# A change to a kernel

A Trainium2 kernel in Tile for eight cores. Each change is traced through the code before it is run; then its result is given, and at the end why.

## The inputs

From the reference program:

~~~python
kernel_name = 'mk_macaron_d1_jaxref_r8_f65872'
~~~

The reference program's inputs, by name, type and shape, before any split over the cores:

~~~text
L0_attn_x: bfloat16 [16, 256, 128]
L0_attn_context: bfloat16 [2, 256, 96]
L0_attn_Wq: bfloat16 [128, 1024]
L0_attn_Wk: bfloat16 [96, 1024]
L0_attn_Wv: bfloat16 [96, 1024]
L0_attn_Wout: bfloat16 [1024, 128]
L0_attn_bout: bfloat16 [128]
L0_ffn_gate_w: bfloat16 [8, 128]
L0_ffn_gate_b: bfloat16 [8]
L0_ffn_expert_bias: bfloat16 [8]
L0_ffn_w1: bfloat16 [8, 128, 512]
L0_ffn_b1: bfloat16 [8, 512]
L0_ffn_w2: bfloat16 [8, 512, 128]
L0_ffn_b2: bfloat16 [8, 128]
~~~

## The kernel

This version passes the check below.

~~~python
from contextlib import ExitStack
from concourse import mybir
import concourse.masks as masks
F32 = mybir.dt.float32
BF16 = mybir.dt.bfloat16
ALU = mybir.AluOpType
ACT = mybir.ActivationFunctionType
AX = mybir.AxisListType
P = 128
D = 128
NCH = 4
NE = 8
NFF = 4
H = 8
NK = 4
C = 96
LOGIT_SCALE = 1.5 * (128 ** -0.5)
GROUPS = [(0, 1), (2, 3)]
VST = 130
LAST = {(1, 2), (3, 2), (5, 2), (7, 2)}
GV = 512 + NK * VST
CORES = ("core_a", "core_b", "hbm")
def input_shard_spec():
    return {
        "L0_attn_x": (CORES, None, None),
        "L0_attn_Wq": (None, CORES),
        "L0_attn_Wk": (None, CORES),
        "L0_attn_Wv": (None, CORES),
        "L0_attn_Wout": (CORES, None),
    }
def kernel(tc, ins, outs):
    nc = tc.nc
    g = lambda k: ins[k][tuple(slice(None) for _ in ins[k].shape)]
    out = outs[0]
    with ExitStack() as st:
        cp = st.enter_context(tc.sbuf_pool(name="const", bufs=1))
        wk = st.enter_context(tc.sbuf_pool(name="work", bufs=2))
        ps = st.enter_context(tc.psum_pool(name="ps", bufs=1))
        def big(shape, dt=F32):
            return ps.tile(shape, dt, name="big", tag="big", bufs=4)
        def yt(shape, dt=F32):
            return ps.tile(shape, dt, name="yt", tag="yt", bufs=2)
        def sm(shape, dt=F32):
            return ps.tile(shape, dt, name="sm", tag="sm", bufs=2)
        x_sb = cp.tile([P, NCH, D], BF16, name="x_sb")
        nc.sync.dma_start(out=x_sb[:], in_=g("L0_attn_x").flatten_outer_dims().rearrange("(p c) d -> p c d", c=NCH))
        w1s = cp.tile([P, NE, 512], BF16, name="w1s")
        w1r = cp.tile([P, NE, 512], BF16, name="w1r")
        w1 = cp.tile([P, NE, 512], BF16, name="w1")
        w2 = cp.tile([P, NE, NFF, D], BF16, name="w2")
        def load_w1(e, n):
            nc.sync.dma_start(out=w1s[1:P, e:e + n, :], in_=g("L0_ffn_w1")[e:e + n, 1:P].rearrange("e d f -> d e f"))
            nc.sync.dma_start(out=w1r[1:P, e:e + n, :], in_=g("L0_ffn_w1")[e:e + n, 0:1].rearrange("e d f -> d e f").broadcast_to([P - 1, n, 512]))
        def load_w2(e, n):
            nc.sync.dma_start(out=w2[:, e:e + n], in_=g("L0_ffn_w2")[e:e + n].rearrange("e (p j) d -> p e j d", j=NFF))
        gw = cp.tile([NE, D], BF16, name="gw")
        nc.scalar.dma_start(out=gw[:], in_=g("L0_ffn_gate_w"))
        nc.scalar.dma_start(out=w1s[0:1, :, :], in_=g("L0_ffn_b1")[None, :, :])
        load_w1(0, 1)
        ctx_n = cp.tile([P, NK, C], BF16, name="ctx_n")
        nc.sync.dma_start(out=ctx_n[:], in_=g("L0_attn_context").flatten_outer_dims().rearrange("(p k) c -> p k c", k=NK))
        wkk = cp.tile([C, D], BF16, name="wkk")
        nc.sync.dma_start(out=wkk[:], in_=g("L0_attn_Wk"))
        load_w2(0, 1)
        wq = cp.tile([P, D], BF16, name="wq")
        nc.sync.dma_start(out=wq[:], in_=g("L0_attn_Wq"))
        load_w1(1, 1)
        load_w2(1, 1)
        wv = cp.tile([C, D], BF16, name="wv")
        nc.sync.dma_start(out=wv[:], in_=g("L0_attn_Wv"))
        wo = cp.tile([P, D], BF16, name="wo")
        nc.sync.dma_start(out=wo[:], in_=g("L0_attn_Wout"))
        for e in (2, 4, 6):
            load_w1(e, 2)
            load_w2(e, 2)
        zer = cp.tile([P, P], BF16, name="zer")
        nc.vector.memset(zer[:], 0.0)
        pre = cp.tile([P, 4], BF16, name="pre")
        nc.scalar.activation(pre[:], zer[:, 0:4], ACT.Exp)
        mhalf = cp.tile([P, NCH], F32, name="mhalf")
        nc.vector.memset(mhalf[:], -0.5)
        ones = cp.tile([P, P], BF16, name="ones")
        nc.vector.memset(ones[:], 1.0)
        nc.vector.memset(w1r[0:1, 0:2, :], 0.0)
        gv = cp.tile([P, GV], BF16, name="gv")
        idb = cp.tile([P, P], BF16, name="idb")
        masks.make_identity(nc, idb[:])
        rank = cp.tile([P, NCH, NE], F32, name="rank")
        nc.gpsimd.iota(rank[:], pattern=[[0, NCH], [-1, NE]], base=NE, channel_multiplier=0, allow_small_or_imprecise_dtypes=True)
        nc.gpsimd.memset(gv[:, 512:].rearrange("p (k v) -> p k v", v=VST)[:, :, 128:130], 1.0)
        gb = cp.tile([P, 2, NE], BF16, name="gb")
        nc.gpsimd.dma_start(out=gb[:, 0, :], in_=g("L0_ffn_gate_b")[None, :].broadcast_to([P, NE]))
        nc.gpsimd.dma_start(out=gb[:, 1, :], in_=g("L0_ffn_expert_bias")[None, :].broadcast_to([P, NE]))
        bo = cp.tile([P, D], BF16, name="bo")
        b2 = cp.tile([NE, D], BF16, name="b2")
        wup = big([P, P])
        for _ in range(24):
            nc.tensor.matmul(wup[:], zer[:], zer[:], start=True, stop=True)
        gb32 = cp.tile([P, NE], F32, name="gb32")
        gwT = cp.tile([P, NE], BF16, name="gwT")
        sgw = cp.tile([P, NE], F32, name="sgw")
        every = cp.tile([P, 8, GV], BF16, name="every")
        def fold_w1(e):
            eng = nc.vector if e in (0, 1, 3) else nc.gpsimd
            eng.tensor_tensor(w1[:, e, :], w1s[:, e, :], w1r[:, e, :], ALU.subtract)
        class Phase:
            pass
        def norm_steps(S, one=False):
            n, cs, x = S.n, S.cs, S.x
            stats = wk.tile([P, n, 6], F32, name="stats")
            mv = wk.tile([P, n, 2], F32, name="mv")
            for i, c in enumerate(cs):
                nc.vector.bn_stats(stats[:, i, :], x[:, c, :])
            for i, c in enumerate(cs):
                nc.vector.bn_aggr(mv[:, i, :], stats[:, i, :])
            ve = wk.tile([P, n], F32, name="ve")
            nc.vector.tensor_scalar(ve[:], mv[:, :, 1], 1e-5, None, ALU.add)
            rs = wk.tile([P, n], F32, name="rs")
            nc.gpsimd.tensor_tensor(rs[:], ve[:], mhalf[:, 0:n], ALU.pow)
            S.mv, S.rs = mv, rs
            yield
            hi = wk.tile([P, n, D], BF16, name="hi")
            f = 1 if one else 0
            if one:
                nc.vector.memset(hi[:, :, 0:1], 1.0)
            for i, c in enumerate(cs):
                nc.vector.tensor_scalar(hi[:, i, f:], x[:, c, f:], mv[:, i, 0:1], rs[:, i:i + 1], ALU.subtract, ALU.mult)
            S.hi = hi
            yield
            S.hiT = wk.tile([P, n * P], BF16, name="hiT")
            t_p = sm([P, n * P], BF16)
            for i in range(n):
                nc.tensor.transpose(t_p[:, i * P:(i + 1) * P], hi[:, i, :], idb[:])
            nc.vector.tensor_copy(S.hiT[:], t_p[:])
            yield
        def pick(S, lg):
            n = S.n
            mx = wk.tile([P, n], F32, name="mx")
            nc.vector.tensor_reduce(mx[:], lg[:], op=ALU.max, axis=AX.X)
            wr = wk.tile([P, n, NE], F32, name="wr")
            for i in range(n):
                nc.vector.scalar_tensor_tensor(wr[:, i, :], lg[:, i, :], mx[:, i:i + 1], rank[:, i, :], ALU.is_ge, ALU.mult)
            wm = wk.tile([P, n], F32, name="wm")
            nc.vector.tensor_reduce(wm[:], wr[:], op=ALU.max, axis=AX.X)
            S.ohh = wk.tile([P, n, NE], F32, name="ohh")
            for i in range(n):
                nc.vector.tensor_scalar(S.ohh[:, i, :], wr[:, i, :], wm[:, i:i + 1], 0.5, ALU.is_equal, ALU.mult)
            S.ohb = wk.tile([P, n, NE], BF16, name="ohb")
            nc.gpsimd.tensor_copy(S.ohb[:], S.ohh[:])
        def gate_raw(S):
            n, cs, x = S.n, S.cs, S.x
            t_p = sm([P, n * P], BF16)
            for i, c in enumerate(cs):
                nc.tensor.transpose(t_p[:, i * P:(i + 1) * P], x[:, c, :], idb[:])
            xT = wk.tile([P, n * P], BF16, name="loT")
            nc.scalar.copy(xT[:], t_p[:])
            yield
            lg_p = sm([P, n, NE])
            for i in range(n):
                nc.tensor.matmul(lg_p[:, i, :], xT[:, i * P:(i + 1) * P], gwT[:], start=True, stop=True)
            nm = wk.tile([P, n], F32, name="nm")
            nc.vector.tensor_scalar(nm[:], S.mv[:, :, 0], -1.0, None, ALU.mult)
            lg = wk.tile([P, n, NE], F32, name="lg")
            for i in range(n):
                nc.vector.scalar_tensor_tensor(lg[:, i, :], sgw[:], nm[:, i:i + 1], lg_p[:, i, :], ALU.mult, ALU.add)
            for i in range(n):
                nc.vector.scalar_tensor_tensor(lg[:, i, :], lg[:, i, :], S.rs[:, i:i + 1], gb32[:], ALU.mult, ALU.add)
            yield
            pick(S, lg)
            yield
        def gate_split(S):
            n, cs, x = S.n, S.cs, S.x
            xn = wk.tile([P, n, D], F32, name="xn")
            for i, c in enumerate(cs):
                nc.gpsimd.tensor_scalar(xn[:, i, :], x[:, c, :], S.mv[:, i, 0:1], S.rs[:, i:i + 1], ALU.subtract, ALU.mult)
            lo = wk.tile([P, n, D], BF16, name="lo")
            nc.gpsimd.tensor_tensor(lo[:], xn[:], S.hi[:], ALU.subtract)
            yield
            yield
            t_p = sm([P, n * P], BF16)
            for i in range(n):
                nc.tensor.transpose(t_p[:, i * P:(i + 1) * P], lo[:, i, :], idb[:])
            loT = wk.tile([P, n * P], BF16, name="loT")
            nc.vector.tensor_copy(loT[:], t_p[:])
            yield
            lg_p = sm([P, n, NE])
            for i in range(n):
                sl = slice(i * P, (i + 1) * P)
                nc.tensor.matmul(lg_p[:, i, :], S.hiT[:, sl], gwT[:], start=True, stop=False)
                nc.tensor.matmul(lg_p[:, i, :], loT[:, sl], gwT[:], start=False, stop=True)
            nc.vector.memset(S.hiT[0:1, :], 1.0)
            lg = wk.tile([P, n, NE], F32, name="lg")
            nc.vector.tensor_tensor(lg[:], lg_p[:], gb32[:, None, :].broadcast_to([P, n, NE]), ALU.add)
            yield
            pick(S, lg)
            yield
        def ffn_phase(x, cs, acc, raw=False, final=None, dve=()):
            S = Phase()
            S.x, S.cs, S.n, S.acc = x, cs, len(cs), acc
            n, N = S.n, S.n * P
            def pro():
                yield from norm_steps(S, one=raw)
                yield from (gate_raw(S) if raw else gate_split(S))
            def bias():
                ot_p = sm([NE, N], BF16)
                for i in range(n):
                    nc.tensor.transpose(ot_p[:, i * P:(i + 1) * P], S.ohb[:, i, :], idb[:])
                ohT = wk.tile([NE, N], BF16, name="ohT")
                nc.scalar.copy(ohT[:], ot_p[:])
                b_p = sm([P, n, D])
                for i in range(n):
                    nc.tensor.matmul(b_p[:, i, :], ohT[:, i * P:(i + 1) * P], b2[:], start=True, stop=True)
                a = acc[:, cs[0]:cs[-1] + 1, :]
                nc.vector.tensor_tensor(a, a, b_p[:], ALU.add)
            def head(e):
                hs = wk.tile([P, NFF, N], BF16, name="hs", bufs=3)
                for jj in range(0, NFF, 2):
                    h_p = big([P, 2, N])
                    for j in (jj, jj + 1):
                        nc.tensor.matmul(h_p[:, j - jj, :], w1[:, e, :].rearrange("d (p j) -> d j p", j=NFF)[:, j, :], S.hiT[:], start=True, stop=True)
                    if (e, jj) in dve:
                        nc.vector.tensor_scalar(hs[:, jj:jj + 2, :], h_p[:], 0.0, None, ALU.max)
                    else:
                        nc.scalar.activation(hs[:, jj:jj + 2, :], h_p[:], ACT.Relu)
                return hs
            def tail(e, hs):
                y_p = yt([P, n, D])
                for i in range(n):
                    for j in range(NFF):
                        nc.tensor.matmul(y_p[:, i, :], hs[:, j, i * P:(i + 1) * P], w2[:, e, j, :], start=(j == 0), stop=(j == NFF - 1))
                for i, c in enumerate(cs):
                    src = x if e == 0 else acc
                    dst = final[:, i * D:(i + 1) * D] if (final is not None and e == NE - 1) else acc[:, c, :]
                    nc.vector.scalar_tensor_tensor(dst, y_p[:, i, :], S.ohh[:, i, e:e + 1], src[:, c, :], ALU.mult, ALU.add)
                if e == 4:
                    bias()
            return pro(), head, tail
        def attn_phase(x, cs, acc):
            S = Phase()
            S.x, S.cs, S.n, S.acc = x, cs, len(cs), acc
            n, N = S.n, S.n * P
            def pro():
                a = slice(cs[0], cs[-1] + 1)
                yield from norm_steps(S)
                nc.gpsimd.tensor_tensor(acc[:, a, :], x[:, a, :], bo[:, None, :].broadcast_to([P, n, D]), ALU.add)
            def head(h):
                ex = wk.tile([P, NK, N], BF16, name="ex", bufs=3)
                for kk in range(0, NK, 2):
                    s_p = big([P, 2, N])
                    for k in (kk, kk + 1):
                        nc.tensor.matmul(s_p[:, k - kk, :], every[:, h, k * P:(k + 1) * P], S.hiT[:], start=True, stop=True)
                    nc.scalar.activation(ex[:, kk:kk + 2, :], s_p[:], ACT.Exp, scale=LOGIT_SCALE)
                return ex
            def tail(h, ex):
                o_p = yt([P, n, 256])
                for i in range(n):
                    for k in range(NK):
                        nc.tensor.matmul(o_p[:, i, 0:129], ex[:, k, i * P:(i + 1) * P], every[:, h, 512 + k * VST:512 + k * VST + 129], start=(k == 0), stop=(k == NK - 1))
                rc = wk.tile([P, n, 1], F32, name="rc")
                nc.vector.reciprocal(rc[:], o_p[:, :, 128:129])
                for i, c in enumerate(cs):
                    nc.vector.scalar_tensor_tensor(acc[:, c, :], o_p[:, i, 0:128], rc[:, i, :], acc[:, c, :], ALU.mult, ALU.add)
            return pro(), head, tail
        def prep():
            t_p = sm([C, NK, P], BF16)
            for k in range(NK):
                nc.tensor.transpose(t_p[:, k, :], ctx_n[:, k, :], idb[:])
            ctxT = cp.tile([C, NK * P], BF16, name="ctxT")
            nc.scalar.copy(ctxT[:], t_p[:].rearrange("c k p -> c (k p)"))
            q_p = sm([P, P], BF16)
            nc.tensor.transpose(q_p[:], wq[:], idb[:])
            wqT = cp.tile([P, P], BF16, name="wqT")
            nc.scalar.copy(wqT[:], q_p[:])
            k_p = big([P, 512])
            nc.tensor.matmul(k_p[:], wkk[:], ctxT[:], start=True, stop=True)
            kT = cp.tile([P, 512], BF16, name="kT")
            nc.scalar.copy(kT[:], k_p[:])
            yield
            nc.vector.tensor_tensor(gb32[:], gb[:, 0, :], gb[:, 1, :], ALU.add)
            g_p = sm([P, NE], BF16)
            nc.tensor.transpose(g_p[:], gw[:], idb[:NE, :NE])
            nc.vector.tensor_copy(gwT[:], g_p[:])
            yield
            s_p = sm([P, NE])
            nc.tensor.matmul(s_p[:], ones[:], gwT[:], start=True, stop=True)
            nc.vector.tensor_copy(sgw[:], s_p[:])
            gg_p = big([P, 512])
            nc.tensor.matmul(gg_p[:], wqT[:], kT[:], start=True, stop=True)
            nc.scalar.copy(gv[:, 0:512], gg_p[:])
            yield
            v_p = big([P, 512])
            nc.tensor.matmul(v_p[:], wv[:], ctxT[:], start=True, stop=True)
            vT = cp.tile([P, 512], BF16, name="vT")
            nc.scalar.copy(vT[:], v_p[:])
            yield
            vo_p = big([P, NK, D])
            for k in range(NK):
                nc.tensor.matmul(vo_p[:, k, :], vT[:, k * P:(k + 1) * P], wo[:], start=True, stop=True)
            nc.vector.tensor_copy(gv[:, 512:].rearrange("p (k v) -> p k v", v=VST)[:, :, 0:128], vo_p[:])
            yield
            nc.gpsimd.dma_start(out=b2[:], in_=g("L0_ffn_b2"))
            nc.gpsimd.dma_start(out=bo[:], in_=g("L0_attn_bout")[None, :].broadcast_to([P, D]))
            with tc.collective(replica_groups=[list(range(8))], shared_outs=[every[:]], sems=1) as cc:
                (recv,) = cc.sems
                cc.remote_dma_broadcast_einops(every[:], gv[:], remote_sem=recv, repeat="R p f -> S p R f")
                cc.wait_inc(recv, 16, acquire=[every[:]])
            yield
        NG = len(GROUPS)
        x1 = [cp.tile([P, NCH, D], F32, name=f"x1_{i}") for i in range(NG)]
        x2 = [cp.tile([P, NCH, D], F32, name=f"x2_{i}") for i in range(NG)]
        x3 = [cp.tile([P, NCH, D], F32, name=f"x3_{i}") for i in range(NG)]
        mine = [cp.tile([P, len(cs) * D], BF16, name=f"mine_{i}") for i, cs in enumerate(GROUPS)]
        full = [cp.tile([P, 8, len(cs) * D], BF16, name=f"full_{i}") for i, cs in enumerate(GROUPS)]
        phases = [ffn_phase(x_sb, cs, x1[i], raw=True) for i, cs in enumerate(GROUPS)]
        phases += [attn_phase(x1[i], cs, x2[i]) for i, cs in enumerate(GROUPS)]
        phases += [ffn_phase(x2[i], cs, x3[i], final=mine[i], dve=LAST if i else ()) for i, cs in enumerate(GROUPS)]
        def advance(gen, k=1):
            for _ in range(k):
                if next(gen, StopIteration) is StopIteration:
                    return
        def exhaust(gen):
            for _ in gen:
                pass
        def chain(*gs):
            for x in gs:
                yield from x
        pr = prep()
        p0 = phases[0][0]
        advance(p0, 1)
        fold_w1(0)
        advance(pr, 1)
        advance(p0, 1)
        advance(pr, 1)
        advance(p0, 1)
        fold_w1(1)
        for e in range(2, NE):
            nc.gpsimd.memset(w1r[0:1, e, :], 0.0)
            fold_w1(e)
        advance(pr, 1)
        advance(p0, 4)
        fill = chain(pr, phases[1][0])
        prev = None
        for pi, (_, head, tail) in enumerate(phases):
            for e in range(8):
                r = head(e)
                if prev is not None:
                    prev[0](*prev[1:])
                prev = (tail, e, r)
                advance(fill, 2 if pi == 0 else 1)
            exhaust(fill)
            fill = phases[pi + 2][0] if pi + 2 < len(phases) else iter(())
        prev[0](*prev[1:])
        ov = out[:, :, :].flatten_outer_dims().rearrange("(r p c) d -> p r c d", r=8, p=P)
        with tc.collective(replica_groups=[list(range(8))], shared_outs=[f[:] for f in full], sems=NG) as cc:
            for i in range(NG):
                cc.remote_dma_broadcast_einops(full[i][:], mine[i][:], remote_sem=cc.sems[i], repeat="R p f -> S p R f")
            for i in range(NG):
                cc.wait_inc(cc.sems[i], 16, acquire=[full[i][:]])
        for i, cs in enumerate(GROUPS):
            nc.sync.dma_start(out=ov[:, :, cs[0]:cs[-1] + 1, :], in_=full[i][:].rearrange("p r (c d) -> p r c d", d=D))
~~~

## The check

Each version is built for the chip and then run in the instruction-level simulator with its race detector on. The run must end, and the outputs must be finite and agree with the reference within bounds. A version can fail by a data race, a semaphore race, a deadlock, NaN or inf, wrong values, a read of memory that it has not written, or a refusal by the build. The simulator fills memory that was never written with NaN and refuses most reads of bytes that still belong to an earlier tile. Tile gives a tile its slot at its first write; tiles of one tag take their slots in the order in which the code first writes them, while other ready work may be reordered; a deadlock over slots is found when the kernel is built.

## Change 1, to the kernel above

~~~diff
--- before.py
+++ after.py
@@ -43,7 +43,8 @@
         def sm(shape, dt=F32):
             return ps.tile(shape, dt, name="sm", tag="sm", bufs=2)
         x_sb = cp.tile([P, NCH, D], BF16, name="x_sb")
-        nc.sync.dma_start(out=x_sb[:], in_=g("L0_attn_x").flatten_outer_dims().rearrange("(p c) d -> p c d", c=NCH))
+        xv = g("L0_attn_x").flatten_outer_dims().rearrange("(p c) d -> p c d", c=NCH)
+        nc.sync.dma_start(out=x_sb[:, 0:2, :], in_=xv[:, 0:2, :])
         w1s = cp.tile([P, NE, 512], BF16, name="w1s")
         w1r = cp.tile([P, NE, 512], BF16, name="w1r")
         w1 = cp.tile([P, NE, 512], BF16, name="w1")
@@ -53,6 +54,8 @@
             nc.sync.dma_start(out=w1r[1:P, e:e + n, :], in_=g("L0_ffn_w1")[e:e + n, 0:1].rearrange("e d f -> d e f").broadcast_to([P - 1, n, 512]))
         def load_w2(e, n):
             nc.sync.dma_start(out=w2[:, e:e + n], in_=g("L0_ffn_w2")[e:e + n].rearrange("e (p j) d -> p e j d", j=NFF))
+        zer = cp.tile([P, P], BF16, name="zer")
+        nc.vector.memset(zer[:], 0.0)
         gw = cp.tile([NE, D], BF16, name="gw")
         nc.scalar.dma_start(out=gw[:], in_=g("L0_ffn_gate_w"))
         nc.scalar.dma_start(out=w1s[0:1, :, :], in_=g("L0_ffn_b1")[None, :, :])
@@ -61,27 +64,29 @@
         nc.sync.dma_start(out=ctx_n[:], in_=g("L0_attn_context").flatten_outer_dims().rearrange("(p k) c -> p k c", k=NK))
         wkk = cp.tile([C, D], BF16, name="wkk")
         nc.sync.dma_start(out=wkk[:], in_=g("L0_attn_Wk"))
+        nc.sync.dma_start(out=w1r[0:1, 1:NE, :].rearrange("p e f -> p (e f)"), in_=zer[0:28, :])
+        load_w1(1, 1)
         load_w2(0, 1)
         wq = cp.tile([P, D], BF16, name="wq")
         nc.sync.dma_start(out=wq[:], in_=g("L0_attn_Wq"))
-        load_w1(1, 1)
+        nc.sync.dma_start(out=x_sb[:, 2:4, :], in_=xv[:, 2:4, :])
+        load_w1(2, 2)
         load_w2(1, 1)
+        load_w2(2, 2)
         wv = cp.tile([C, D], BF16, name="wv")
         nc.sync.dma_start(out=wv[:], in_=g("L0_attn_Wv"))
         wo = cp.tile([P, D], BF16, name="wo")
         nc.sync.dma_start(out=wo[:], in_=g("L0_attn_Wout"))
-        for e in (2, 4, 6):
+        for e in (4, 6):
             load_w1(e, 2)
             load_w2(e, 2)
-        zer = cp.tile([P, P], BF16, name="zer")
-        nc.vector.memset(zer[:], 0.0)
         pre = cp.tile([P, 4], BF16, name="pre")
         nc.scalar.activation(pre[:], zer[:, 0:4], ACT.Exp)
         mhalf = cp.tile([P, NCH], F32, name="mhalf")
         nc.vector.memset(mhalf[:], -0.5)
         ones = cp.tile([P, P], BF16, name="ones")
         nc.vector.memset(ones[:], 1.0)
-        nc.vector.memset(w1r[0:1, 0:2, :], 0.0)
+        nc.vector.memset(w1r[0:1, 0:1, :], 0.0)
         gv = cp.tile([P, GV], BF16, name="gv")
         idb = cp.tile([P, P], BF16, name="idb")
         masks.make_identity(nc, idb[:])
@@ -93,18 +98,16 @@
         nc.gpsimd.dma_start(out=gb[:, 1, :], in_=g("L0_ffn_expert_bias")[None, :].broadcast_to([P, NE]))
         bo = cp.tile([P, D], BF16, name="bo")
         b2 = cp.tile([NE, D], BF16, name="b2")
-        wup = big([P, P])
-        for _ in range(24):
-            nc.tensor.matmul(wup[:], zer[:], zer[:], start=True, stop=True)
         gb32 = cp.tile([P, NE], F32, name="gb32")
         gwT = cp.tile([P, NE], BF16, name="gwT")
         sgw = cp.tile([P, NE], F32, name="sgw")
         every = cp.tile([P, 8, GV], BF16, name="every")
         def fold_w1(e):
-            eng = nc.vector if e in (0, 1, 3) else nc.gpsimd
+            eng = nc.vector if e in (0, 2) else nc.gpsimd
             eng.tensor_tensor(w1[:, e, :], w1s[:, e, :], w1r[:, e, :], ALU.subtract)
         class Phase:
             pass
+        S0 = []
         def norm_steps(S, one=False):
             n, cs, x = S.n, S.cs, S.x
             stats = wk.tile([P, n, 6], F32, name="stats")
@@ -198,9 +201,11 @@
             S = Phase()
             S.x, S.cs, S.n, S.acc = x, cs, len(cs), acc
             n, N = S.n, S.n * P
+            S0.append(S)
             def pro():
                 yield from norm_steps(S, one=raw)
-                yield from (gate_raw(S) if raw else gate_split(S))
+                if not raw or cs[0]:
+                    yield from (gate_raw(S) if raw else gate_split(S))
             def bias():
                 ot_p = sm([NE, N], BF16)
                 for i in range(n):
@@ -261,42 +266,35 @@
                 for i, c in enumerate(cs):
                     nc.vector.scalar_tensor_tensor(acc[:, c, :], o_p[:, i, 0:128], rc[:, i, :], acc[:, c, :], ALU.mult, ALU.add)
             return pro(), head, tail
-        def prep():
+        ctxT = cp.tile([C, NK * P], BF16, name="ctxT")
+        wqT = cp.tile([P, P], BF16, name="wqT")
+        kT = cp.tile([P, 512], BF16, name="kT")
+        vT = cp.tile([P, 512], BF16, name="vT")
+        def prep_T():
             t_p = sm([C, NK, P], BF16)
             for k in range(NK):
                 nc.tensor.transpose(t_p[:, k, :], ctx_n[:, k, :], idb[:])
-            ctxT = cp.tile([C, NK * P], BF16, name="ctxT")
             nc.scalar.copy(ctxT[:], t_p[:].rearrange("c k p -> c (k p)"))
+        def prep():
             q_p = sm([P, P], BF16)
             nc.tensor.transpose(q_p[:], wq[:], idb[:])
-            wqT = cp.tile([P, P], BF16, name="wqT")
             nc.scalar.copy(wqT[:], q_p[:])
             k_p = big([P, 512])
             nc.tensor.matmul(k_p[:], wkk[:], ctxT[:], start=True, stop=True)
-            kT = cp.tile([P, 512], BF16, name="kT")
             nc.scalar.copy(kT[:], k_p[:])
             yield
-            nc.vector.tensor_tensor(gb32[:], gb[:, 0, :], gb[:, 1, :], ALU.add)
-            g_p = sm([P, NE], BF16)
-            nc.tensor.transpose(g_p[:], gw[:], idb[:NE, :NE])
-            nc.vector.tensor_copy(gwT[:], g_p[:])
-            yield
-            s_p = sm([P, NE])
-            nc.tensor.matmul(s_p[:], ones[:], gwT[:], start=True, stop=True)
-            nc.vector.tensor_copy(sgw[:], s_p[:])
             gg_p = big([P, 512])
             nc.tensor.matmul(gg_p[:], wqT[:], kT[:], start=True, stop=True)
             nc.scalar.copy(gv[:, 0:512], gg_p[:])
             yield
             v_p = big([P, 512])
             nc.tensor.matmul(v_p[:], wv[:], ctxT[:], start=True, stop=True)
-            vT = cp.tile([P, 512], BF16, name="vT")
             nc.scalar.copy(vT[:], v_p[:])
             yield
             vo_p = big([P, NK, D])
             for k in range(NK):
                 nc.tensor.matmul(vo_p[:, k, :], vT[:, k * P:(k + 1) * P], wo[:], start=True, stop=True)
-            nc.vector.tensor_copy(gv[:, 512:].rearrange("p (k v) -> p k v", v=VST)[:, :, 0:128], vo_p[:])
+            nc.scalar.copy(gv[:, 512:].rearrange("p (k v) -> p k v", v=VST)[:, :, 0:128], vo_p[:])
             yield
             nc.gpsimd.dma_start(out=b2[:], in_=g("L0_ffn_b2"))
             nc.gpsimd.dma_start(out=bo[:], in_=g("L0_attn_bout")[None, :].broadcast_to([P, D]))
@@ -324,31 +322,67 @@
         def chain(*gs):
             for x in gs:
                 yield from x
+        E = mybir.EngineType
+        wup = big([P, P])
+        def warm(k):
+            for _ in range(k):
+                nc.tensor.matmul(wup[:], zer[:], zer[:], start=True, stop=True)
         pr = prep()
         p0 = phases[0][0]
-        advance(p0, 1)
-        fold_w1(0)
-        advance(pr, 1)
-        advance(p0, 1)
-        advance(pr, 1)
-        advance(p0, 1)
-        fold_w1(1)
-        for e in range(2, NE):
-            nc.gpsimd.memset(w1r[0:1, e, :], 0.0)
-            fold_w1(e)
-        advance(pr, 1)
-        advance(p0, 4)
-        fill = chain(pr, phases[1][0])
+        p1 = phases[1][0]
+        with tc.manual_schedule(engines={E.PE, E.DVE, E.Activation, E.Pool}):
+            warm(18)
+            advance(p0)
+            g_p = sm([P, NE], BF16)
+            nc.tensor.transpose(g_p[:], gw[:], idb[:NE, :NE])
+            nc.vector.tensor_copy(gwT[:], g_p[:])
+            raw = gate_raw(S0[0])
+            next(raw)
+            warm(4)
+            s_p = sm([P, NE])
+            nc.tensor.matmul(s_p[:], ones[:], gwT[:], start=True, stop=True)
+            nc.vector.tensor_copy(sgw[:], s_p[:])
+            nc.vector.tensor_tensor(gb32[:], gb[:, 0, :], gb[:, 1, :], ALU.add)
+            fold_w1(0)
+            warm(4)
+            prep_T()
+            warm(6)
+            advance(p0)
+            advance(p0)
+            next(raw)
+            fold_w1(1)
+        order = [(0, 0), (0, 1), (0, 2), (0, 3)]
+        for e in range(4, 8):
+            order += [(1, e - 4), (0, e)]
+        order += [(1, e) for e in range(4, 8)]
+        for p in range(2, 6):
+            order += [(p, e) for e in range(8)]
+        fills = {}
+        def at(u, gen, k=1):
+            fills.setdefault(u, []).append((gen, k))
+        at(0, raw)
+        for u in range(4):
+            at(u, p1, 2)
+        for u in range(4, 9):
+            at(u, pr)
+        at(1, pr)
+        for u in range(12, 16):
+            at(u, phases[2][0], 1 if u < 15 else 9)
+        for p in range(3, 6):
+            for k in range(8):
+                at(8 * (p - 1) + k, phases[p][0], 1 if k < 7 else 9)
+        folds = {0: 2, 1: 3, 3: 4, 5: 5, 7: 6, 9: 7}
         prev = None
-        for pi, (_, head, tail) in enumerate(phases):
-            for e in range(8):
-                r = head(e)
-                if prev is not None:
-                    prev[0](*prev[1:])
-                prev = (tail, e, r)
-                advance(fill, 2 if pi == 0 else 1)
-            exhaust(fill)
-            fill = phases[pi + 2][0] if pi + 2 < len(phases) else iter(())
+        for u, (p, e) in enumerate(order):
+            _, head, tail = phases[p]
+            r = head(e)
+            if prev is not None:
+                prev[0](*prev[1:])
+            prev = (tail, e, r)
+            for gen, k in fills.get(u, ()):
+                advance(gen, k)
+            if u in folds:
+                fold_w1(folds[u])
         prev[0](*prev[1:])
         ov = out[:, :, :].flatten_outer_dims().rearrange("(r p c) d -> p r c d", r=8, p=P)
         with tc.collective(replica_groups=[list(range(8))], shared_outs=[f[:] for f in full], sems=NG) as cc:
~~~

### Trace

1. Hunks in order.
- `x_sb` is loaded in two halves through `xv`.
- `zer` and its memset move up.
- A DMA fills `w1r[0:1, 1:NE, :]` from `zer[0:28, :]`; the weight loads are reordered; the memset of `w1r` shrinks to expert 0.
- `wup` moves to the end (tag big, 4 slots), behind `warm`.
- `fold_w1` puts experts 0 and 2 on VectorE and the rest on GpSimd.
- `S0` collects the phases' `S`; phase 0's `pro` no longer runs `gate_raw`.
- `prep` loses the context transposes (now `prep_T`) and the gate stages; `vo_p` is evacuated by `nc.scalar.copy`.
- A `tc.manual_schedule` block holds the opening; `order`, `fills` and `folds` drive the main loop.

2. `x_sb` halves. Phase 0 has `cs = (0, 1)` and reads chunks 0 and 1, written by `x_sb[:, 0:2, :]`. Phase 1 reads 2 and 3, written by `x_sb[:, 2:4, :]`. Both DMAs precede the readers in the code, so Tile gives each reader its wait.

3. Row 0 of `w1r`. The destination is 7 × 512 = 3584 elements on one partition; the source is 28 × 128 = 3584. Byte counts agree and both are BF16. Is a `[1, 3584]` destination against a `[28, 128]` source accepted? The Trainium skill does not say that the two patterns must have one shape; the builder's check is not printed. This stays a modest risk. `zer` is memset earlier in the code, so the source is written. Rows 1 to 127 come from `load_w1`, row 0 of expert 0 from the memset; together all of `w1r` is covered.

4. The moved PSUM work. Order of first writes in tag sm (2 slots) inside the manual block: `g_p`, the `t_p` of `gate_raw`, `s_p`, the `t_p` of `prep_T`, the `t_p` of `norm_steps`, `lg_p`. Could program order on TensorE starve a slot?
- `s_p` needs `g_p` released, which is the copy into `gwT`, earlier on VectorE.
- `prep_T` needs the raw `t_p` released by `nc.scalar.copy(xT[:], t_p[:])`, earlier on ScalarE.
- The `norm_steps` tile needs `sgw` copied, which stands before `fold_w1(0)` on VectorE.
- `lg_p` needs `ctxT` copied on ScalarE.

Each release stands earlier in its own queue and depends only on still earlier work, so there is no cycle. `wup` holds one big slot until `warm(6)`, and no other big tile is opened in that block.

5. Operands of the opening. `gwT` is written before `s_p` reads it; `sgw`, `gb32`, `S.mv` and `S.rs` precede the second `next(raw)`. `S0[0]` is phase 0, since `phases` builds it first. GpSimd's `fold_w1(1)` has SBUF operands only. The new `nc.scalar.copy` reads PSUM and writes SBUF, which ScalarE may do.

6. Loop order: u = 0..3 are (0,0)..(0,3); u = 4 is (1,0); u = 5 is (0,4); u = 6 is (1,1); u = 7 is (0,5); u = 11 is (0,7); u = 12..15 are (1,4)..(1,7). Each trip runs `head(e)` for u, then the tail of u−1, then the fills, then the folds.

7. Folds against heads. Expert 2 is folded at u = 0, used at u = 2; 3 at u = 1, used at 3; 4 at u = 3, used at 5; 5 at u = 5, used at 7; 6 at u = 7, used at 9; 7 at u = 9, used at 11. Phase 1 uses each later. All are written before being read.

8. Gate results. `raw`'s third step, `pick`, runs at u = 0; the tail of (0,0), which reads `S.ohh`, runs at u = 1. Phase 1's `p1` gets two steps at each of u = 0..3, eight in all, for six yields and the end; `head(0)` of phase 1 is at u = 4. Both hold. Phase 2's prologue starts at u = 12 after the tail of (0,7), which completes `x1[0]`.

9. The stages of `prep`. As printed now:
- stage 1: `q_p`, `k_p`
- stage 2: `gg_p`
- stage 3: `v_p`
- stage 4: `vo_p`
- stage 5: `nc.gpsimd.dma_start(out=b2[:], ...)`, `bo`, and the collective

The fills are `for u in range(4, 9): at(u, pr)` and `at(1, pr)`. Hence stage 1 at u = 1, stage 2 at u = 4, stage 3 at u = 5, stage 4 at u = 6, stage 5 at u = 7, the end at u = 8. Nothing in the manual block advances `pr`.

10. Does anybody read `b2` before u = 7? `tail` runs `if e == 4: bias()`, and `bias` does `nc.tensor.matmul(b_p[:, i, :], ohT[...], b2[:], start=True, stop=True)`. Phase 0's (0,4) stands at u = 5, so its tail runs at u = 6, just after the head of (1,1) and before that trip's fill. Its `b2` read is issued in the code at u = 6; the only write of `b2` is issued at u = 7.

In the earlier kernel `prep` had advanced three stages before the loop, and two per trip followed, so stage 6 with `b2` ran at trip 1, well before the tail of expert 4 at trip 5. That margin is gone.

11. What does such a read see? Tile derives a read-after-write edge only from a write that precedes the read in the code. Here the DMA comes later, so it is made to wait for the matmul instead. The matmul reads `b2` when nothing has written it, and `b2` has no other writer: the declaration `b2 = cp.tile([NE, D], BF16, name="b2")` only names it. Also, its slot is assigned at its first write, which has not come. If the read ran, it would meet NaN fill, which the product adds into `x1[0]`; the unwritten read comes first.

12. Remaining places. `bo` is read in phase 2's and phase 3's prologues, from u = 15 on, after u = 7. `every` is first read at u = 16, after the collective. Phase 1's `bias()` comes from (1,4) at u = 12, run at u = 13, after `b2` is written. Only phase 0 is caught.

13. Weighing. The early read of `b2` is certain on any schedule, because it follows from code order. The shape of the `w1r` DMA is only a possible refusal. The forecast is a read of memory that was never written, at phase 0's bias matmul.

Verdict before the run: it reads memory that it has not written, or goes out of bounds (chance of passing: 4 in 100).

### Result

The version read memory that it had not written, or went out of bounds.

~~~text
concourse.bass_interp.WorkerFailure: Worker process crashed during simulation: 1 (exit code 1), 2 (exit code 1), 3 (exit code 1), 4 (exit code 1), 5 (exit code 1), 6 (exit code 1), 7 (exit code 1), 8 (exit code 1)
Worker 1 raised RuntimeError: Attempt to read data for sbuf tensor b2_161 (id: 26) accessed memory that's uninitialized
(The other workers' errors are in this exception's `raised`, and on stderr.)
~~~

## Trying a fix

Steps 9 to 11 found this fault. `b2_161` is the `b2` tile, read by `bias()` in the tail of (0,4) at u = 6, while its only write waits in stage 5 of `prep`, at u = 7. The load must stand before that read in the code.

~~~diff
--- before.py
+++ after.py
@@ -99,4 +99,5 @@
         bo = cp.tile([P, D], BF16, name="bo")
         b2 = cp.tile([NE, D], BF16, name="b2")
+        nc.gpsimd.dma_start(out=b2[:], in_=g("L0_ffn_b2"))
         gb32 = cp.tile([P, NE], F32, name="gb32")
         gwT = cp.tile([P, NE], BF16, name="gwT")
@@ -297,5 +298,4 @@
             nc.scalar.copy(gv[:, 512:].rearrange("p (k v) -> p k v", v=VST)[:, :, 0:128], vo_p[:])
             yield
-            nc.gpsimd.dma_start(out=b2[:], in_=g("L0_ffn_b2"))
             nc.gpsimd.dma_start(out=bo[:], in_=g("L0_attn_bout")[None, :].broadcast_to([P, D]))
             with tc.collective(replica_groups=[list(range(8))], shared_outs=[every[:]], sems=1) as cc:
~~~

With the load beside the declaration of `b2`, both `bias()` calls of phases 0 and 1, and the later ones, get a wait on a write that precedes them. `b2` has its own slot in a pool of one buffer per name, so no space is added. `bo` keeps its place before u = 15. The remaining risk is a fault after u = 6 that the crash hid, in the collectives or the values; the traced prologue order shows none. Chance of passing: 88 in 100.

The patched version passed the check.

The run confirms that a load of `b2` beside its declaration lets every core finish with correct values; the patched version was not run on a chip. It cures the fault by giving the matmul a write to wait for. It gives up only the late issue of that one load. Moving it into the first stage of `prep`, traced at u = 1, would also precede the read; no run tested that.

## Why change 1 failed

The rule comes from the code together with Tile's tracking of accesses in traced order: a read gets its read-after-write wait only from writes traced before it.

In the first kernel three stages of `prep` ran before the loop and two per trip, so the load was traced in trip 1 and `bias()` in trip 5.

A chip (not run) would be harmed: the matmul would take whatever bytes lay there as `b2`, and VectorE would add its product into `x1[0]`.

The trace in hindsight. Step 10 decided it, and its trip numbers hold on a recount, as do the six advances of `pr` in step 9. Step 1's summary is loose: `wup` moves to just before the `tc.manual_schedule` block, not to the end, and only `ffn_phase` appends to `S0`.

Step 3 rested on an unprinted builder check: whether a one-partition destination of 3584 elements may take a `[28, 128]` source. The failing version was built and simulated, and the patched version keeps that DMA and passes, so the build accepts it. The slot order of step 4 likewise raised no deadlock. Step 11's remark on the slot of `b2` was not needed. The trace named no second fault, and the patched version showed none.

To carry over. When generator stages that hold loads are respread over a reordered loop, tabulate the trip at which each load is traced against the trip of its first reader, counting tails one trip late and before that trip's fills.
